# A change to a kernel

A Trainium2 kernel in raw Bass for eight cores. Each change is traced through the code before it is run; then its result is given, and at the end why.

## The inputs

From the reference program:

~~~python
kernel_name = 'mk_conv_preact_d2_conv_nhwc192_fe9032'
_drawn_inputs = setup_inputs
def setup_inputs(seed: int = 0):
    np.random.seed(seed)
    _w = jnp.asarray
    def _rec_inputs():
        import jax
        import jax.numpy as jnp
        _gk = jax.random.key(seed)
        x = -0.0003482 + 1 * jax.random.normal(jax.random.fold_in(_gk, 1), (4, 128, 192, 192), jnp.float32)
        return x
    x = _rec_inputs()
    def _L0_conv_setup():
        import jax, jax.numpy as jnp
        import numpy as np
        K_SIZE = 7
        key = jax.random.key(seed)
        k0, k1, k2, k3 = jax.random.split(key, 4)
        B, C, H, W = (4, 128, 192, 192)
        O, K = (128, K_SIZE)
        x = jax.random.normal(k0, (B, C, H, W), dtype=jnp.float32)
        offsets = jax.random.normal(k1, (B, K, H, W), dtype=jnp.float32) * 0.5
        tumor_center = jax.random.uniform(k2, (B, 2), dtype=jnp.float32) * H
        kernel_w = jax.random.normal(k3, (O * K, C), dtype=jnp.float32) / np.sqrt(C)
        kernel_b = jnp.zeros((O * K,), dtype=jnp.float32)
        return {'x': x, 'offsets': offsets, 'tumor_center': tumor_center, 'kernel_w': kernel_w, 'kernel_b': kernel_b}
    _L0_conv_all = _L0_conv_setup()
    _L0_conv_in = {k: v for k, v in _L0_conv_all.items() if k in ('offsets', 'tumor_center', 'kernel_w', 'kernel_b', )}
    del _L0_conv_all
    def _L1_conv_setup():
        import jax, jax.numpy as jnp
        import numpy as np
        K_SIZE = 7
        key = jax.random.key(seed)
        k0, k1, k2, k3 = jax.random.split(key, 4)
        B, C, H, W = (4, 128, 192, 192)
        O, K = (128, K_SIZE)
        x = jax.random.normal(k0, (B, C, H, W), dtype=jnp.float32)
        offsets = jax.random.normal(k1, (B, K, H, W), dtype=jnp.float32) * 0.5
        tumor_center = jax.random.uniform(k2, (B, 2), dtype=jnp.float32) * H
        kernel_w = jax.random.normal(k3, (O * K, C), dtype=jnp.float32) / np.sqrt(C)
        kernel_b = jnp.zeros((O * K,), dtype=jnp.float32)
        return {'x': x, 'offsets': offsets, 'tumor_center': tumor_center, 'kernel_w': kernel_w, 'kernel_b': kernel_b}
    _L1_conv_all = _L1_conv_setup()
    _L1_conv_in = {k: v for k, v in _L1_conv_all.items() if k in ('offsets', 'tumor_center', 'kernel_w', 'kernel_b', )}
    del _L1_conv_all
    return {
        "x": x,
        "L0_conv_offsets": _L0_conv_in["offsets"],
        "L0_conv_tumor_center": _L0_conv_in["tumor_center"],
        "L0_conv_kernel_w": _L0_conv_in["kernel_w"],
        "L0_conv_kernel_b": _L0_conv_in["kernel_b"],
        "L1_conv_offsets": _L1_conv_in["offsets"],
        "L1_conv_tumor_center": _L1_conv_in["tumor_center"],
        "L1_conv_kernel_w": _L1_conv_in["kernel_w"],
        "L1_conv_kernel_b": _L1_conv_in["kernel_b"],
    }
def setup_inputs(seed=0):
    import zlib
    import numpy as np
    out = dict(_drawn_inputs(seed))
    spreads = {'L0_conv_kernel_b': (0.0, 0.1), 'L1_conv_kernel_b': (0.0, 0.1)}
    factors = {}
    for name, (base, spread) in spreads.items():
        noise = np.random.default_rng([zlib.crc32(name.encode()), seed]).standard_normal(out[name].shape)
        drawn = base * np.exp(spread * noise) if base else spread * noise
        out[name] = jnp.asarray(drawn.astype(out[name].dtype))
    for name, factor in factors.items():
        out[name] = (out[name] * factor).astype(out[name].dtype)
    return out
~~~

## The kernel

This version passes the check below.

~~~python
from contextlib import ExitStack
import concourse.bass as bass
from concourse import mybir
F32 = mybir.dt.float32
F32R = mybir.dt.float32r
BF16 = mybir.dt.bfloat16
ALU = mybir.AluOpType
ACT = mybir.ActivationFunctionType
AX = mybir.AxisListType
CORES = 8
C = 128
TAPS = 7
ALL_GROUPS = 32
EPS = 1e-5
LAYERS = 2
ORDER = "00001001001100100111000011111111"
BATCHES = (((0, 1), ()), ((2,), ()), ((3,), ()), ((4,), (0, 1)), ((5, 6), ()),
           ((7,), (2, 3)), ((8, 9), (4,)), ((10, 11), (5, 6, 7)), ((12, 13, 14, 15), ()), ((), (8, 9, 10, 11)),
           ((), (12, 13, 14, 15)))
HI0_SLOTS = (-1, -1, 0, 0, 2, 3, 3, 4, 4, 6, 6, 9, 12, 14, 14, 16)
SQUARE0_SLOTS = (-1, -1, -1, 0, 1, 2, 3, 5, 7, 8, 10, 11, 12, 13, 15, 16)
SQUARE1_SLOTS = (1, 2, 3, 5, 6, 8, 9, 11, 17, 19, 19, 20, 23, 24, 24, 25)
HI1_ON_ACT = (14,)
HI1_AHEAD = 2
HI_RING = (6, 4)
LO_RING = 4
S_RING = 2
SPREAD = (0.5, 0.75)
ADD_BY_DMA = tuple(range(14))
DMA_ADD_BEHIND = 3
Y_RING = 4
W0_AFTER, W1_AFTER = 1, 2
WARM_UP = (14, 14)
W1_SLOT = 2
S_BANKS = 3
Z_BANKS = 2
UNITS = 2
STEPS = ("mean", "squared mean", "variance", "guarded variance", "inverse", "mean W 1", "kept inverse", "bias of s",
         "correction", "std", "beta")
WINDOW = 7
GAPS = 4
class Plan:
    def __init__(self, groups):
        self.jobs = [(int(layer), ORDER[:p].count(layer)) for p, layer in enumerate(ORDER)]
        assert sorted(self.jobs) == [(layer, g) for layer in range(LAYERS) for g in range(groups)]
        self.slot = {job: p for p, job in enumerate(self.jobs)}
        self.chain_of, self.column, self.chains, columns = {}, {}, [], 0
        for n, batch in enumerate(BATCHES):
            batch_jobs = [(layer, g) for layer in range(LAYERS) for g in batch[layer]]
            for job in batch_jobs:
                self.chain_of[job], self.column[job] = n, columns
                columns += 1
            first = min(self.slot[job] for job in batch_jobs)
            fed = max(max(HI0_SLOTS[g], SQUARE0_SLOTS[g]) if layer == 0 else SQUARE1_SLOTS[g]
                      for layer, g in batch_jobs)
            fed = max(fed, first - 1 - WINDOW)
            if n > 1:
                fed = max(fed, self.chains[-1][2][-1] // GAPS)
            start, gaps = GAPS * (fed + 1), GAPS * (first - fed - 1)
            assert n == 0 or fed < first - 1
            share = SPREAD[gaps > GAPS] * gaps / len(STEPS)
            self.chains.append((fed, first, [start + int(share * i) for i in range(len(STEPS))]))
        self.columns = columns
        self.act = {p: [] for p in range(-1, len(self.jobs))}
        for p, work in self.act.items():
            work += [("hi", 1, g) for g in HI1_ON_ACT if self.slot[1, g] == p + HI1_AHEAD]
            work += [("hi", 0, g) for g in range(groups) if HI0_SLOTS[g] == p]
            work += [("square", 0, g) for g in range(groups) if g > 0 and SQUARE0_SLOTS[g] == p]
            work += [("square", 1, g) for g in range(groups) if SQUARE1_SLOTS[g] == p]
        self.roots = {(p, i): [] for p in range(len(self.jobs)) for i in range(2)}
        for n, (_, first, gaps) in enumerate(self.chains):
            if n > 0:
                p = gaps[STEPS.index("guarded variance")] // GAPS
                self.roots[(p + 1, 0) if p + 1 < first else (p, 1)].append(n)
    def count(self, kind, layer, g):
        done = 0
        for p in sorted(self.act):
            for k, l, i in self.act[p]:
                done += k == kind
                if (k, l, i) == (kind, layer, g):
                    return done
        raise KeyError((kind, layer, g))
def build(nc, x, w0, b0, w1, b1, out):
    GROUPS, _, N = x.shape
    COUNT = C * N
    S_COLS = N // S_BANKS
    UNIT = N // UNITS
    Z_COLS = UNIT // Z_BANKS
    plan = Plan(GROUPS)
    jobs, slot, chains = plan.jobs, plan.slot, plan.chains
    assert UNITS == 2 and max(S_COLS, Z_COLS) <= 512 and S_COLS * S_BANKS == Z_COLS * Z_BANKS * UNITS == N
    ctx = ExitStack()
    with ctx:
        def sb(name, shape, dt=F32):
            return ctx.enter_context(nc.sbuf_tensor(name, shape, dt))
        def sem(name):
            return ctx.enter_context(nc.semaphore(name))
        x_sb = sb("x_sb", [C, GROUPS, N])
        x_hi = [sb(f"x_hi{l}", [C, HI_RING[l], N], F32R) for l in range(LAYERS)]
        x_lo = sb("x_lo", [C, LO_RING, N], F32R)
        s_sb = sb("s_sb", [C, S_RING, N])
        y_sb = sb("y_sb", [C, Y_RING, N])
        act_junk = sb("act_junk", [C, 2, N], BF16)
        dve_junk = sb("dve_junk", [C, N], BF16)
        x_sums = sb("x_sums", [C, 2, GROUPS])
        y_sum = sb("y_sum", [C, UNITS, GROUPS])
        x1_squares = sb("x1_squares", [C, GROUPS])
        mean = sb("mean", [C, plan.columns])
        squared_mean = sb("squared_mean", [C, plan.columns])
        mean_w = sb("mean_w", [C, plan.columns])
        var = sb("var", [C, plan.columns])
        squared_root = sb("squared_root", [C, plan.columns])
        root = sb("root", [C, plan.columns])
        inv_var = sb("inv_var", [C, plan.columns])
        s_bias = sb("s_bias", [C, plan.columns])
        beta = sb("beta", [C, plan.columns])
        w_in = sb("w_in", [C, LAYERS, TAPS * C])
        b_in = sb("b_in", [C, LAYERS, TAPS])
        w_sum = sb("w_sum", [C, LAYERS, C])
        w_row = sb("w_row", [C, LAYERS])
        b_sum = sb("b_sum", [C, LAYERS])
        wt1 = sb("wt1", [C, C])
        wt_hi = sb("wt_hi", [C, LAYERS, C], F32R)
        wt_lo = sb("wt_lo", [C, LAYERS, C], F32R)
        ones = sb("ones", [C, 512], F32R)
        averaging = sb("averaging", [C, C])
        ident = sb("ident", [C, C])
        s_ps = ctx.enter_context(nc.psum_tensor("s_ps", [C, S_BANKS, 512], F32))
        z_ps = ctx.enter_context(nc.psum_tensor("z_ps", [C, UNITS, Z_BANKS, 512], F32))
        stat_ps = ctx.enter_context(nc.psum_tensor("stat_ps", [C, 512], F32))
        turned = (z_ps[:, 0, 0, 0:C], s_ps[:, S_BANKS - 1, S_COLS:S_COLS + C])
        names = ("var", "inverse", "correction", "std")
        chain_ps = stat_ps[:, 64:64 + len(names) * 16].rearrange("p (i k) -> p i k", k=16)
        x_loaded = [sem(f"x_loaded{g}") for g in range(GROUPS)]
        w_loaded = [sem(f"w_loaded{l}") for l in range(LAYERS)]
        stored = sem("stored")
        ident_ready = sem("ident_ready")
        consts_ready = sem("consts_ready")
        w_summed = [sem(f"w_summed{l}") for l in range(LAYERS)]
        w_turned = sem("w_turned")
        w_hi_ready = sem("w_hi_ready")
        w_ready = sem("w_ready")
        hi_ready = sem("hi_ready")
        hi1_ready = sem("hi1_ready")
        first_lo_ready = sem("first_lo_ready")
        lo_ready = sem("lo_ready")
        squared = sem("squared")
        first_squared = sem("first_squared")
        sums_ready = sem("sums_ready")
        s_ready = sem("s_ready")
        prod_ready = sem("prod_ready")
        y_ready = sem("y_ready")
        added = sem("added")
        y_added = [sem(f"y_added{g}") for g in ADD_BY_DMA]
        stat_ready = sem("stat_ready")
        step_done = sem("step_done")
        root_ready = sem("root_ready")
        def wait(e, s, value):
            if value > 0:
                e.wait_ge(s, value)
        def wait_step(e, n, name):
            e.wait_ge(step_done, len(STEPS) * n + STEPS.index(name) + 1)
        def span(n, layer=None):
            first = sum(len(groups) for batch in BATCHES[:n] for groups in batch)
            k0, k1 = (len(groups) for groups in BATCHES[n])
            at, end = {None: (0, k0 + k1), 0: (0, k0), 1: (k0, k0 + k1)}[layer]
            return slice(first + at, first + end), slice(at, end)
        def hi_of(layer, g):
            return x_hi[layer][:, g % HI_RING[layer]]
        def wait_hi(e, layer, g):
            if layer == 1 and g not in HI1_ON_ACT:
                e.wait_ge(hi1_ready, g + 1 - sum(i < g for i in HI1_ON_ACT))
            else:
                e.wait_ge(hi_ready, plan.count("hi", layer, g))
        def wait_hi_free(e, layer, g):
            if g >= HI_RING[layer]:
                e.wait_ge(prod_ready, UNITS * (slot[layer, g - HI_RING[layer]] + 1))
        def by_dma(p):
            layer, g = jobs[p]
            return layer == 1 and g in ADD_BY_DMA
        def added_count(p, a):
            return sum(1 if a == 0 and q == p else UNITS for q in range(p + 1) if not by_dma(q))
        def wait_z_free(e, p, a):
            if p >= 0 and by_dma(p):
                e.wait_ge(y_ready, UNITS * p + a + 1)
            elif p >= 0:
                e.wait_ge(added, added_count(p, a))
        def unit_of(tile, a):
            return tile[:, UNIT * a:UNIT * (a + 1)].rearrange("p (k n) -> p k n", k=Z_BANKS)
        block = ctx.enter_context(nc.Block())
        @block.sync
        def _(sp):
            def load_w(l, w, b):
                sp.dma_start(w_in[:, l], w.rearrange("(o k) c -> o (k c)", k=TAPS)).then_inc(w_loaded[l], 16)
                sp.dma_start(b_in[:, l], b.rearrange("(o k) -> o k", k=TAPS)).then_inc(w_loaded[l], 16)
            for g in range(GROUPS):
                sp.dma_start(x_sb[:, g], x[g]).then_inc(x_loaded[g], 16)
                if g == W0_AFTER:
                    load_w(0, w0, b0)
                if g == W1_AFTER:
                    load_w(1, w1, b1)
            for g in range(GROUPS - 1):
                if g in ADD_BY_DMA:
                    sp.wait_ge(y_added[g], 16)
                else:
                    sp.wait_ge(added, added_count(slot[1, g], 1))
                sp.dma_start(out[g], x_sb[:, g]).then_inc(stored, 16)
            last = GROUPS - 1
            for a in range(UNITS):
                part = slice(UNIT * a, UNIT * (a + 1))
                sp.wait_ge(added, added_count(slot[1, last], a))
                sp.dma_start(out[last][:, part], x_sb[:, last, part]).then_inc(stored, 16)
            sp.wait_ge(stored, 16 * (GROUPS + UNITS - 1))
        @block.scalar
        def _(act):
            def weights_hi(l):
                nc.scalar.activation(wt_hi[:, l], turned[l], ACT.Copy).then_inc(w_hi_ready, 1)
            def split_hi(layer, g):
                wait_hi_free(act, layer, g)
                if layer == 0:
                    act.wait_ge(x_loaded[g], 16)
                    nc.scalar.activation(hi_of(0, g), x_sb[:, g], ACT.Copy,
                                         accum_out=x_sums[:, 0, g:g + 1]).then_inc(hi_ready, 1)
                else:
                    act.wait_ge(added, added_count(slot[0, g], 1))
                    nc.scalar.activation(hi_of(1, g), x_sb[:, g], ACT.Copy).then_inc(hi_ready, 1)
            def square(layer, g):
                n = plan.count("square", layer, g)
                if layer == 0:
                    act.wait_ge(x_loaded[g], 16)
                else:
                    act.wait_ge(added, added_count(slot[0, g], 1))
                wait(act, squared, n - 2)
                to = x_sums[:, 1, g:g + 1] if layer == 0 else x1_squares[:, g:g + 1]
                nc.scalar.activation(act_junk[:, n % 2], x_sb[:, g], ACT.Square,
                                     accum_out=to).then_inc(squared, 1)
            def take_root(n):
                of, _ = span(n)
                wait_step(act, n, "guarded variance")
                nc.scalar.activation(root[:, of], var[:, of], ACT.Sqrt).then_inc(root_ready, 1)
                act.wait_ge(root_ready, 2 * n + 1)
                nc.scalar.activation(squared_root[:, of], root[:, of], ACT.Square).then_inc(root_ready, 1)
            def scale_sums(p):
                layer, g = jobs[p]
                column = plan.column[layer, g]
                wait_step(act, plan.chain_of[layer, g], "bias of s")
                act.wait_ge(sums_ready, p + 1)
                wait(act, y_ready, UNITS * (p + 1 - S_RING))
                nc.scalar.activation(s_sb[:, p % S_RING].rearrange("p (k n) -> p k n", k=S_BANKS),
                                     s_ps[:, :, 0:S_COLS], ACT.Identity, scale=inv_var[:, column:column + 1],
                                     bias=s_bias[:, column:column + 1]).then_inc(s_ready, 1)
            nc.scalar.preload_act_table(ACT.Sqrt)
            for kind, layer, g in plan.act[-1]:
                if kind == "hi":
                    split_hi(layer, g)
                else:
                    square(layer, g)
            act.wait_ge(w_turned, 1)
            weights_hi(0)
            take_root(0)
            for p in range(len(jobs)):
                if p == W1_SLOT:
                    act.wait_ge(sums_ready, p + 1)
                    nc.scalar.activation(wt1[:], turned[1], ACT.Copy).then_inc(w_hi_ready, 1)
                    weights_hi(1)
                scale_sums(p)
                for n in plan.roots[p, 0]:
                    take_root(n)
                for kind, layer, g in plan.act[p]:
                    if kind == "hi":
                        split_hi(layer, g)
                    else:
                        square(layer, g)
                for n in plan.roots[p, 1]:
                    take_root(n)
        @block.gpsimd
        def _(pool):
            nc.gpsimd.memset(ident[:], 0.0).then_inc(ident_ready, 1)
            pool.wait_ge(ident_ready, 1)
            nc.gpsimd.affine_select(out=ident[:], in_=ident[:], compare_op=ALU.not_equal, fill=1.0, base=0,
                                    pattern=[[-1, C]], channel_multiplier=1).then_inc(ident_ready, 1)
            def add_by_dma(p):
                g = jobs[p][1]
                pool.wait_ge(y_ready, UNITS * (p + 1))
                nc.gpsimd.dma_start(x_sb[:, g], y_sb[:, g % Y_RING], accum_op=ALU.add).then_inc(y_added[g], 16)
            for p, (layer, g) in enumerate(jobs):
                if p >= DMA_ADD_BEHIND and by_dma(p - DMA_ADD_BEHIND):
                    add_by_dma(p - DMA_ADD_BEHIND)
                ahead = p + 1
                if ahead < len(jobs) and jobs[ahead][0] == 1 and jobs[ahead][1] not in HI1_ON_ACT:
                    nxt = jobs[ahead][1]
                    pool.wait_ge(added, added_count(slot[0, nxt], 1))
                    wait_hi_free(pool, 1, nxt)
                    nc.gpsimd.tensor_scalar(hi_of(1, nxt), x_sb[:, nxt], 1.0, 0.0, ALU.mult,
                                            ALU.add).then_inc(hi1_ready, 1)
                if p == W1_SLOT + 1:
                    pool.wait_ge(w_hi_ready, LAYERS + 1)
                    nc.gpsimd.tensor_tensor(wt_lo[:, 1], wt1[:], wt_hi[:, 1].bitcast(F32),
                                            ALU.subtract).then_inc(w_ready, 1)
                if p == 0:
                    continue
                wait_hi(pool, layer, g)
                wait(pool, prod_ready, UNITS * (p + 1 - LO_RING))
                nc.gpsimd.tensor_tensor(x_lo[:, p % LO_RING], x_sb[:, g], hi_of(layer, g).bitcast(F32),
                                        ALU.subtract).then_inc(lo_ready, 1)
            for p in range(len(jobs) - DMA_ADD_BEHIND, len(jobs)):
                if by_dma(p):
                    add_by_dma(p)
        @block.tensor
        def _(pe):
            def turn_weights(l):
                pe.wait_ge(w_summed[l], 1)
                nc.tensor.transpose(turned[l], w_sum[:, l], ident[:]).then_inc(w_turned, 1)
            def add_channels(n):
                wait(pe, step_done, len(STEPS) * n)
                k = sum(len(groups) for groups in BATCHES[n])
                (_, at0), (_, at1) = span(n, 0), span(n, 1)
                mean_and_sq = stat_ps[:, 0:2 * k].rearrange("p (j g) -> p j g", j=2)
                for layer, groups in enumerate(BATCHES[n]):
                    for g in groups:
                        if (layer, g) == (0, 0):
                            pe.wait_ge(first_squared, 1)
                        else:
                            pe.wait_ge(squared, plan.count("square", layer, g))
                    if groups and layer == 0:
                        of = slice(groups[0], groups[-1] + 1)
                        pe.wait_ge(hi_ready, plan.count("hi", 0, groups[-1]))
                        mm = nc.tensor.matmul(mean_and_sq[:, :, at0], averaging[:], x_sums[:, :, of], start=True,
                                              stop=True)
                    if groups and layer == 1:
                        of = slice(groups[0], groups[-1] + 1)
                        pe.wait_ge(y_ready, UNITS * (slot[0, groups[-1]] + 1))
                        sums = (x_sums[:, 0, of], y_sum[:, 0, of], y_sum[:, 1, of])
                        for i, part in enumerate(sums):
                            nc.tensor.matmul(mean_and_sq[:, 0, at1], averaging[:], part, start=i == 0,
                                             stop=i == len(sums) - 1)
                        mm = nc.tensor.matmul(mean_and_sq[:, 1, at1], averaging[:], x1_squares[:, of], start=True,
                                              stop=True)
                mm.then_inc(stat_ready, 1)
            def channel_sums(p):
                layer, g = jobs[p]
                if p == 0:
                    pe.wait_ge(first_lo_ready, 1)
                else:
                    pe.wait_ge(lo_ready, p)
                wait_hi(pe, layer, g)
                wait(pe, s_ready, p)
                if p == W1_SLOT:
                    turn_weights(1)
                for part, tile in enumerate((hi_of(layer, g), x_lo[:, p % LO_RING])):
                    for k in range(S_BANKS):
                        mm = nc.tensor.matmul(s_ps[:, k, 0:S_COLS], ones[:, 0:C], tile[:, S_COLS * k:S_COLS * (k + 1)],
                                              start=part == 0, stop=part == 1)
                mm.then_inc(sums_ready, 1)
            def products(p, a):
                layer, g = jobs[p]
                hi, lo = hi_of(layer, g), x_lo[:, p % LO_RING]
                pe.wait_ge(w_ready, layer + 1)
                wait_z_free(pe, p - 1, a)
                terms = ((wt_hi, hi), (wt_hi, lo), (wt_lo, hi))
                for n, (wt, tile) in enumerate(terms):
                    for k in range(Z_BANKS):
                        mm = nc.tensor.matmul(z_ps[:, a, k, 0:Z_COLS], wt[:, layer], unit_of(tile, a)[:, k],
                                              start=n == 0, stop=n == len(terms) - 1)
                mm.then_inc(prod_ready, 1)
            def warm_up(count):
                for _ in range(count):
                    nc.tensor.matmul(z_ps[:, 1, 1], ones[:, 0:C], ones[:], start=True, stop=True)
            pe.wait_ge(consts_ready, 2)
            warm_up(WARM_UP[0])
            channel_sums(0)
            pe.wait_ge(ident_ready, 2)
            turn_weights(0)
            add_channels(0)
            for n, chain in enumerate(chains):
                if n > 0 and chain[0] < 0:
                    add_channels(n)
            warm_up(WARM_UP[1])
            for p in range(len(jobs)):
                products(p, 0)
                if p + 1 < len(jobs):
                    channel_sums(p + 1)
                products(p, 1)
                for n, chain in enumerate(chains):
                    if n > 0 and chain[0] == p:
                        add_channels(n)
        @block.vector
        def _(dve):
            def sum_taps(l):
                dve.wait_ge(w_loaded[l], 32)
                nc.vector.tensor_reduce(w_sum[:, l], w_in[:, l].rearrange("p (k c) -> p c k", k=TAPS), AX.X,
                                        ALU.add).then_inc(w_summed[l], 1)
                nc.vector.tensor_reduce(b_sum[:, l:l + 1], b_in[:, l], AX.X, ALU.add).then_inc(w_summed[l], 1)
                dve.wait_ge(w_summed[l], 1)
                nc.vector.tensor_reduce(w_row[:, l:l + 1], w_sum[:, l], AX.X, ALU.add).then_inc(w_summed[l], 1)
            def weights_lo():
                dve.wait_ge(w_hi_ready, 1)
                nc.vector.tensor_tensor(wt_lo[:, 0], turned[0], wt_hi[:, 0].bitcast(F32),
                                        ALU.subtract).then_inc(w_ready, 1)
            def step(n, i):
                name = STEPS[i]
                of, at = span(n)
                k = at.stop
                mean_ps, mean_sq = stat_ps[:, 0:k], stat_ps[:, k:2 * k]
                ps = {key: chain_ps[:, j, 0:k] for j, key in enumerate(names)}
                if name == "mean":
                    dve.wait_ge(stat_ready, n + 1)
                    op = nc.vector.tensor_copy(mean[:, of], mean_ps)
                if name == "squared mean":
                    wait_step(dve, n, "mean")
                    op = nc.vector.tensor_tensor(squared_mean[:, of], mean_ps, mean[:, of], ALU.mult)
                if name == "variance":
                    wait_step(dve, n, "squared mean")
                    op = nc.vector.tensor_tensor(ps["var"], mean_sq, squared_mean[:, of], ALU.subtract)
                if name == "guarded variance":
                    wait_step(dve, n, "variance")
                    op = nc.vector.tensor_scalar(var[:, of], ps["var"], 0.0, EPS, ALU.max, ALU.add)
                if name == "inverse":
                    wait_step(dve, n, "guarded variance")
                    op = nc.vector.reciprocal(ps["inverse"], var[:, of])
                if name == "mean W 1":
                    for l in range(LAYERS):
                        if BATCHES[n][l]:
                            to, part = span(n, l)
                            dve.wait_ge(w_summed[l], 3)
                            op = nc.vector.tensor_scalar(mean_w[:, to], stat_ps[:, part], w_row[:, l:l + 1], None, ALU.mult)
                if name == "kept inverse":
                    wait_step(dve, n, "inverse")
                    op = nc.vector.tensor_copy(inv_var[:, of], ps["inverse"])
                if name == "bias of s":
                    wait_step(dve, n, "inverse")
                    op = nc.vector.scalar_tensor_tensor(out=s_bias[:, of], in0=ps["inverse"], scalar=-float(C),
                                                        in1=mean[:, of], op0=ALU.mult, op1=ALU.mult)
                if name == "correction":
                    wait_step(dve, n, "inverse")
                    dve.wait_ge(root_ready, 2 * (n + 1))
                    op = nc.vector.scalar_tensor_tensor(out=ps["correction"], in0=ps["inverse"], scalar=-0.5,
                                                        in1=squared_root[:, of], op0=ALU.mult, op1=ALU.mult)
                if name == "std":
                    wait_step(dve, n, "correction")
                    op = nc.vector.scalar_tensor_tensor(out=ps["std"], in0=ps["correction"], scalar=1.5,
                                                        in1=root[:, of], op0=ALU.add, op1=ALU.mult)
                if name == "beta":
                    wait_step(dve, n, "std")
                    for l in range(LAYERS):
                        if BATCHES[n][l]:
                            to, part = span(n, l)
                            op = nc.vector.scalar_tensor_tensor(
                                out=beta[:, to], in0=chain_ps[:, names.index("std"), part],
                                scalar=b_sum[:, l:l + 1], in1=mean_w[:, to], op0=ALU.mult, op1=ALU.subtract)
                op.then_inc(step_done, 1)
            def steps_due(gap):
                for n, (_, _, gaps) in enumerate(chains):
                    for i in range(len(STEPS)):
                        if n > 0 and gaps[i] == gap:
                            step(n, i)
            def multiply(p, a):
                layer, g = jobs[p]
                column = plan.column[layer, g]
                dve.wait_ge(s_ready, p + 1)
                dve.wait_ge(prod_ready, UNITS * p + a + 1)
                z = to = z_ps[:, a, :, 0:Z_COLS]
                if by_dma(p):
                    if g >= Y_RING:
                        dve.wait_ge(y_added[g - Y_RING], 16)
                    to = unit_of(y_sb[:, g % Y_RING], a)
                nc.vector.scalar_tensor_tensor(out=to, in0=z, scalar=beta[:, column:column + 1],
                                               in1=unit_of(s_sb[:, p % S_RING], a), op0=ALU.add, op1=ALU.mult,
                                               accum_out=None if layer else y_sum[:, a, g:g + 1]).then_inc(y_ready, 1)
            def add(p, a):
                layer, g = jobs[p]
                dve.wait_ge(y_ready, UNITS * p + a + 1)
                z, xs = z_ps[:, a, :, 0:Z_COLS], unit_of(x_sb[:, g], a)
                nc.vector.tensor_tensor(xs, z, xs, ALU.add).then_inc(added, 1)
            nc.vector.memset(ones[:].bitcast(F32), 1.0).then_inc(consts_ready, 1)
            nc.vector.memset(averaging[:], 1.0 / COUNT).then_inc(consts_ready, 1)
            dve.wait_ge(x_loaded[0], 16)
            nc.vector.scalar_tensor_tensor(out=dve_junk[:], in0=x_sb[:, 0], scalar=1.0, in1=x_sb[:, 0],
                                           op0=ALU.mult, op1=ALU.mult,
                                           accum_out=x_sums[:, 1, 0:1]).then_inc(first_squared, 1)
            wait_hi(dve, *jobs[0])
            nc.vector.tensor_tensor(x_lo[:, 0], x_sb[:, 0], hi_of(0, 0).bitcast(F32),
                                    ALU.subtract).then_inc(first_lo_ready, 1)
            sum_taps(0)
            for i in range(len(STEPS)):
                if STEPS[i] == "correction":
                    weights_lo()
                step(0, i)
            sum_taps(1)
            for p, (layer, g) in enumerate(jobs):
                wait_step(dve, plan.chain_of[layer, g], "beta")
                for a in range(UNITS):
                    multiply(p, a)
                    steps_due(GAPS * p + 2 * a)
                    if not by_dma(p):
                        add(p, a)
                    steps_due(GAPS * p + 2 * a + 1)
def kernel(x, L0_conv_offsets, L0_conv_tumor_center, L0_conv_kernel_w, L0_conv_kernel_b,
           L1_conv_offsets, L1_conv_tumor_center, L1_conv_kernel_w, L1_conv_kernel_b):
    import numpy as np
    import concourse.bacc as bacc
    from concourse.bass_utils import run_bass_kernel_spmd
    x = np.asarray(x)
    B, _, H, W = x.shape
    per_image = CORES // B
    groups, gw = ALL_GROUPS // per_image, W // ALL_GROUPS
    shared = {"w0": L0_conv_kernel_w, "b0": L0_conv_kernel_b, "w1": L1_conv_kernel_w, "b1": L1_conv_kernel_b}
    shared = {n: np.ascontiguousarray(a) for n, a in shared.items()}
    cut = x.reshape(B, C, H, per_image, groups, gw).transpose(0, 3, 4, 1, 2, 5)
    cut = np.ascontiguousarray(cut).reshape(CORES, groups, C, H * gw)
    nc = bacc.Bacc("TRN2", target_bir_lowering=False, num_devices=1, dynamic_dma_scratch_size=4096)
    arrays = {"x": cut[0], **shared}
    aps = [nc.dram_tensor(n, a.shape, mybir.dt.from_np(a.dtype), kind="ExternalInput").ap() for n, a in arrays.items()]
    out = nc.dram_tensor("out", cut[0].shape, mybir.dt.from_np(x.dtype), kind="ExternalOutput").ap()
    build(nc, *aps, out)
    run = run_bass_kernel_spmd(nc, [{"x": cut[i], **shared} for i in range(CORES)], core_ids=list(range(CORES)))
    joined = np.stack([run.results[i]["out"] for i in range(CORES)])
    joined = joined.reshape(B, per_image, groups, C, H, gw).transpose(0, 3, 4, 1, 2, 5)
    return np.ascontiguousarray(joined).reshape(B, C, H, W)
~~~

## The check

Each version is built for the chip and then run in the instruction-level simulator with its race detector on. The run must end, and the outputs must be finite and agree with the reference within bounds. A version can fail by a data race, a semaphore race, a deadlock, NaN or inf, wrong values, a read of memory that it has not written, or a refusal by the build. The simulator fills memory that was never written with NaN and refuses most reads of bytes that still belong to an earlier tile.

## Change 1, to the kernel above

~~~diff
--- before.py
+++ after.py
@@ -20,15 +20,15 @@
 HI0_SLOTS = (-1, -1, 0, 0, 2, 3, 3, 4, 4, 6, 6, 9, 12, 14, 14, 16)
 SQUARE0_SLOTS = (-1, -1, -1, 0, 1, 2, 3, 5, 7, 8, 10, 11, 12, 13, 15, 16)
 SQUARE1_SLOTS = (1, 2, 3, 5, 6, 8, 9, 11, 17, 19, 19, 20, 23, 24, 24, 25)
-HI1_ON_ACT = (14,)
+HI1_ON_ACT = ()
+UNSPLIT = (11, 13, 15)
+POOL_ADDS = (11, 13)
+Y_RING = 2
 HI1_AHEAD = 2
 HI_RING = (6, 4)
 LO_RING = 4
 S_RING = 2
 SPREAD = (0.5, 0.75)
-ADD_BY_DMA = tuple(range(14))
-DMA_ADD_BEHIND = 3
-Y_RING = 4
 W0_AFTER, W1_AFTER = 1, 2
 WARM_UP = (14, 14)
 W1_SLOT = 2
@@ -124,6 +124,7 @@
         wt_lo = sb("wt_lo", [C, LAYERS, C], F32R)
         ones = sb("ones", [C, 512], F32R)
         averaging = sb("averaging", [C, C])
+        whole_ones = sb("whole_ones", [C, C])
         ident = sb("ident", [C, C])
         s_ps = ctx.enter_context(nc.psum_tensor("s_ps", [C, S_BANKS, 512], F32))
         z_ps = ctx.enter_context(nc.psum_tensor("z_ps", [C, UNITS, Z_BANKS, 512], F32))
@@ -151,7 +152,7 @@
         prod_ready = sem("prod_ready")
         y_ready = sem("y_ready")
         added = sem("added")
-        y_added = [sem(f"y_added{g}") for g in ADD_BY_DMA]
+        pool_added = sem("pool_added")
         stat_ready = sem("stat_ready")
         step_done = sem("step_done")
         root_ready = sem("root_ready")
@@ -169,19 +170,24 @@
             return x_hi[layer][:, g % HI_RING[layer]]
         def wait_hi(e, layer, g):
             if layer == 1 and g not in HI1_ON_ACT:
-                e.wait_ge(hi1_ready, g + 1 - sum(i < g for i in HI1_ON_ACT))
+                e.wait_ge(hi1_ready, g + 1 - sum(i < g for i in UNSPLIT))
             else:
                 e.wait_ge(hi_ready, plan.count("hi", layer, g))
         def wait_hi_free(e, layer, g):
             if g >= HI_RING[layer]:
                 e.wait_ge(prod_ready, UNITS * (slot[layer, g - HI_RING[layer]] + 1))
-        def by_dma(p):
+        def unsplit(p):
             layer, g = jobs[p]
-            return layer == 1 and g in ADD_BY_DMA
+            return layer == 1 and g in UNSPLIT
+        def on_pool(p):
+            layer, g = jobs[p]
+            return layer == 1 and g in POOL_ADDS
         def added_count(p, a):
-            return sum(1 if a == 0 and q == p else UNITS for q in range(p + 1) if not by_dma(q))
+            return sum(1 if a == 0 and q == p else UNITS for q in range(p + 1) if not on_pool(q))
+        def lo_count(p):
+            return sum(not unsplit(q) for q in range(1, p + 1))
         def wait_z_free(e, p, a):
-            if p >= 0 and by_dma(p):
+            if p >= 0 and on_pool(p):
                 e.wait_ge(y_ready, UNITS * p + a + 1)
             elif p >= 0:
                 e.wait_ge(added, added_count(p, a))
@@ -200,8 +206,8 @@
                 if g == W1_AFTER:
                     load_w(1, w1, b1)
             for g in range(GROUPS - 1):
-                if g in ADD_BY_DMA:
-                    sp.wait_ge(y_added[g], 16)
+                if g in POOL_ADDS:
+                    sp.wait_ge(pool_added, UNITS * (POOL_ADDS.index(g) + 1))
                 else:
                     sp.wait_ge(added, added_count(slot[1, g], 1))
                 sp.dma_start(out[g], x_sb[:, g]).then_inc(stored, 16)
@@ -279,15 +285,16 @@
             pool.wait_ge(ident_ready, 1)
             nc.gpsimd.affine_select(out=ident[:], in_=ident[:], compare_op=ALU.not_equal, fill=1.0, base=0,
                                     pattern=[[-1, C]], channel_multiplier=1).then_inc(ident_ready, 1)
-            def add_by_dma(p):
+            def add_on_pool(p):
                 g = jobs[p][1]
-                pool.wait_ge(y_ready, UNITS * (p + 1))
-                nc.gpsimd.dma_start(x_sb[:, g], y_sb[:, g % Y_RING], accum_op=ALU.add).then_inc(y_added[g], 16)
+                for a in range(UNITS):
+                    pool.wait_ge(y_ready, UNITS * p + a + 1)
+                    part = slice(UNIT * a, UNIT * (a + 1))
+                    nc.gpsimd.tensor_tensor(x_sb[:, g, part], x_sb[:, g, part], y_sb[:, POOL_ADDS.index(g) % Y_RING, part],
+                                            ALU.add).then_inc(pool_added, 1)
             for p, (layer, g) in enumerate(jobs):
-                if p >= DMA_ADD_BEHIND and by_dma(p - DMA_ADD_BEHIND):
-                    add_by_dma(p - DMA_ADD_BEHIND)
                 ahead = p + 1
-                if ahead < len(jobs) and jobs[ahead][0] == 1 and jobs[ahead][1] not in HI1_ON_ACT:
+                if ahead < len(jobs) and jobs[ahead][0] == 1 and not unsplit(ahead):
                     nxt = jobs[ahead][1]
                     pool.wait_ge(added, added_count(slot[0, nxt], 1))
                     wait_hi_free(pool, 1, nxt)
@@ -297,15 +304,14 @@
                     pool.wait_ge(w_hi_ready, LAYERS + 1)
                     nc.gpsimd.tensor_tensor(wt_lo[:, 1], wt1[:], wt_hi[:, 1].bitcast(F32),
                                             ALU.subtract).then_inc(w_ready, 1)
-                if p == 0:
+                if p > 0 and on_pool(p - 1):
+                    add_on_pool(p - 1)
+                if p == 0 or unsplit(p):
                     continue
                 wait_hi(pool, layer, g)
                 wait(pool, prod_ready, UNITS * (p + 1 - LO_RING))
                 nc.gpsimd.tensor_tensor(x_lo[:, p % LO_RING], x_sb[:, g], hi_of(layer, g).bitcast(F32),
                                         ALU.subtract).then_inc(lo_ready, 1)
-            for p in range(len(jobs) - DMA_ADD_BEHIND, len(jobs)):
-                if by_dma(p):
-                    add_by_dma(p)
         @block.tensor
         def _(pe):
             def turn_weights(l):
@@ -339,10 +345,18 @@
                 mm.then_inc(stat_ready, 1)
             def channel_sums(p):
                 layer, g = jobs[p]
+                if unsplit(p):
+                    pe.wait_ge(added, added_count(slot[0, g], 1))
+                    wait(pe, s_ready, p)
+                    for k in range(S_BANKS):
+                        mm = nc.tensor.matmul(s_ps[:, k, 0:S_COLS], whole_ones[:], x_sb[:, g, S_COLS * k:S_COLS * (k + 1)],
+                                              start=True, stop=True)
+                    mm.then_inc(sums_ready, 1)
+                    return
                 if p == 0:
                     pe.wait_ge(first_lo_ready, 1)
                 else:
-                    pe.wait_ge(lo_ready, p)
+                    pe.wait_ge(lo_ready, lo_count(p))
                 wait_hi(pe, layer, g)
                 wait(pe, s_ready, p)
                 if p == W1_SLOT:
@@ -357,6 +371,12 @@
                 hi, lo = hi_of(layer, g), x_lo[:, p % LO_RING]
                 pe.wait_ge(w_ready, layer + 1)
                 wait_z_free(pe, p - 1, a)
+                if unsplit(p):
+                    for k in range(Z_BANKS):
+                        mm = nc.tensor.matmul(z_ps[:, a, k, 0:Z_COLS], wt1[:], unit_of(x_sb[:, g], a)[:, k], start=True,
+                                              stop=True)
+                    mm.then_inc(prod_ready, 1)
+                    return
                 terms = ((wt_hi, hi), (wt_hi, lo), (wt_lo, hi))
                 for n, (wt, tile) in enumerate(terms):
                     for k in range(Z_BANKS):
@@ -366,7 +386,7 @@
             def warm_up(count):
                 for _ in range(count):
                     nc.tensor.matmul(z_ps[:, 1, 1], ones[:, 0:C], ones[:], start=True, stop=True)
-            pe.wait_ge(consts_ready, 2)
+            pe.wait_ge(consts_ready, 3)
             warm_up(WARM_UP[0])
             channel_sums(0)
             pe.wait_ge(ident_ready, 2)
@@ -460,10 +480,8 @@
                 dve.wait_ge(s_ready, p + 1)
                 dve.wait_ge(prod_ready, UNITS * p + a + 1)
                 z = to = z_ps[:, a, :, 0:Z_COLS]
-                if by_dma(p):
-                    if g >= Y_RING:
-                        dve.wait_ge(y_added[g - Y_RING], 16)
-                    to = unit_of(y_sb[:, g % Y_RING], a)
+                if on_pool(p):
+                    to = unit_of(y_sb[:, POOL_ADDS.index(g) % Y_RING], a)
                 nc.vector.scalar_tensor_tensor(out=to, in0=z, scalar=beta[:, column:column + 1],
                                                in1=unit_of(s_sb[:, p % S_RING], a), op0=ALU.add, op1=ALU.mult,
                                                accum_out=None if layer else y_sum[:, a, g:g + 1]).then_inc(y_ready, 1)
@@ -474,6 +492,7 @@
                 nc.vector.tensor_tensor(xs, z, xs, ALU.add).then_inc(added, 1)
             nc.vector.memset(ones[:].bitcast(F32), 1.0).then_inc(consts_ready, 1)
             nc.vector.memset(averaging[:], 1.0 / COUNT).then_inc(consts_ready, 1)
+            nc.vector.memset(whole_ones[:], 1.0).then_inc(consts_ready, 1)
             dve.wait_ge(x_loaded[0], 16)
             nc.vector.scalar_tensor_tensor(out=dve_junk[:], in0=x_sb[:, 0], scalar=1.0, in1=x_sb[:, 0],
                                            op0=ALU.mult, op1=ALU.mult,
@@ -492,7 +511,7 @@
                 for a in range(UNITS):
                     multiply(p, a)
                     steps_due(GAPS * p + 2 * a)
-                    if not by_dma(p):
+                    if not on_pool(p):
                         add(p, a)
                     steps_due(GAPS * p + 2 * a + 1)
 def kernel(x, L0_conv_offsets, L0_conv_tumor_center, L0_conv_kernel_w, L0_conv_kernel_b,
~~~

### Trace

1. Hunks in order.
 - Constants: `HI1_ON_ACT = ()`, `UNSPLIT = (11, 13, 15)`, `POOL_ADDS = (11, 13)`, `Y_RING = 2`. The DMA-add constants go.
 - `whole_ones` is added, 512 B per partition. `y_sb` shrinks with the ring.
 - The semaphores `y_added` become one `pool_added`.
 - Helpers: the `wait_hi` count, `unsplit`, `on_pool`, `added_count`, `lo_count`, `wait_z_free`.
 - Sync: stores of groups 11 and 13 wait on `pool_added`, the others on `added`.
 - Pool: `add_on_pool(p - 1)` replaces the accumulate DMA. It sits before the `x_lo` subtraction of slot p. Unsplit slots get no hi and no lo.
 - PE: fp32 matmuls in `channel_sums` and `products` for unsplit slots; `consts_ready` wait 3.
 - DVE: `multiply` writes `y_sb` only for Pool slots, `add` runs for all others, and a third memset is added.

2. Numbers. N = 192 * 6 = 1152, UNIT = 576, S_COLS = 384, Z_COLS = 288. From `ORDER`, layer 1 sits in slots 4, 7, 10, 11, 14, 17, 18, 19 (g 0..7) and 24..31 (g 8..15). So g 11 is slot 27, g 12 slot 28, g 13 slot 29, g 14 slot 30 and g 15 slot 31.

3. Space and constants. `y_sb` falls from 4 to 2 tiles of 4608 B while `whole_ones` adds 512 B, so SBUF use falls. `whole_ones` is written by the third DVE memset, and PE opens with `pe.wait_ge(consts_ready, 3)`, which covers every later PE read.

4. Are the fp32 matmuls legal and fed? `wt1` and `x_sb` are both F32 in SBUF, 288 or 384 moving columns, each output inside one 2 KiB bank. `wt1` is written by ACT with `.then_inc(w_hi_ready, 1)`. Pool waits `LAYERS + 1` = 3 on that semaphore before its `w_ready` increment, and PE waits `w_ready` 2 for layer 1. The read is ordered after the write.

5. Hi counts. Is `g + 1 - sum(i < g for i in UNSPLIT)` right for g = 12? It gives 13 - 1 = 12; Pool's hi tiles up to there are g 0..10 and 12, which is 12. For g = 14: 15 - 2 = 13, with g 0..10, 12 and 14 giving 13. For g = 0: 1. With `HI1_ON_ACT` empty, `hi_ready` counts only layer 0 and `plan.count` follows it. Ring reuse for g = 12 waits on the products of g 8, `prod_ready` 2 * 25 = 50, issued by PE in slot 24. The counts hold.

6. Lo counts. `lo_count(26)` = 26, `lo_count(28)` = 27, `lo_count(30)` = 28. Pool increments `lo_ready` once for each split slot from 1, so the 27th increment belongs to slot 28.

7. Layer-1 adds on DVE, first trip, slot 4 (g 0). `multiply(4, 0)` writes z in place, `add` waits `y_ready` 9, then writes `x_sb` unit 0. The Pool readers of `x_sb[:, 0]` finished before `lo_ready` 4, which PE waited on before the sums and products; the multiply waits on `prod_ready` 9. The ACT square of g 0 precedes its chain, whose beta the DVE waits on. PE's next write of unit a, in slot 5, waits `added_count(4, a)`, 9 for a = 0 and 10 for a = 1. All `added` increments come from the DVE queue, which the Trainium skill's PSUM page calls strict FIFO. No open pair here.

8. Unsplit slot reads against the add, last trip, slot 31. `add(31, 0)` writes unit 0 while `products(31, 1)` may still read unit 1: disjoint columns. `channel_sums(31)` read the whole tile, but the multiply waits `s_ready` 32, which follows `sums_ready` 32. Closed. `y_sb` uses slot 0 for g 11 and slot 1 for g 13, each once, so no reuse wait is needed.

9. Pool add, slot 27. At Pool's trip p = 28:
 - `ahead` = 29 is unsplit, so no hi is made.
 - `if p > 0 and on_pool(p - 1)` holds, so `add_on_pool(27)` comes next.
 - It runs `pool.wait_ge(y_ready, UNITS * p + a + 1)` with 55, then with 56.
 - Only then does the subtraction for slot 28 follow, with `.then_inc(lo_ready, 1)`, the 27th increment.

 Can `y_ready` reach 56 before `lo_ready` reaches 27?

10. The DVE side. The 56th `y_ready` increment is `multiply(27, 1)`, which does `dve.wait_ge(prod_ready, UNITS * p + a + 1)` = 56. That 56th `prod_ready` increment comes from `products(27, 1)`.

11. The PE side. In trip p = 27 the program order is `products(p, 0)`, then `channel_sums(p + 1)`, then `products(p, 1)`. `channel_sums(28)` is a split slot (g 12), so it takes the ordinary path with `pe.wait_ge(lo_ready, lo_count(p))` = 27. That wait stands in PE's stream ahead of `products(27, 1)`. The Trainium skill's tensor engine page gives matmuls as starting and completing in program order, with only weight loads pulled forward, so nothing lets those products pass.

12. The cycle is therefore: PE at `lo_ready` 27 needs Pool's lo of slot 28; Pool is at `y_ready` 56; DVE is at `prod_ready` 56; PE has not reached that product. Could another increment open it? `lo_ready` is incremented only by Pool's subtraction and has 26 by then. `y_ready` comes only from `multiply`, 55 at most. `prod_ready` comes only from `products`, 55 at most. None opens it. The removed code issued the DMA add three slots behind, when the later products were already past; the new one is one slot behind.

13. Is the same true of slot 29? Pool trip 30 would wait `y_ready` 60 before lo of slot 30, while PE needs `lo_ready` 28 before `products(29, 1)`. The same cycle, never reached.

14. Does anything stop the run earlier? Slots 0..26 have no Pool add and no unsplit tile. PE's `channel_sums(27)` waits `added_count` of slot[0, 11] = 16, which is 34, long past. Hi of slot 28 is made in Pool trip 27, whose `prod_ready` wait of 50 is met. ACT's layer-1 squares wait for `added` counts of earlier DVE work, such as 2 for g 0. The chain schedule keeps its slots. Stores of groups 0..10 wait on `added` and touch tiles no longer written. No earlier fault is found.

15. Weighing. The cycle of steps 9 to 12 rests on program order in three queues and on exact counts, so it holds on every schedule. The forecast is a hang in slot 27, with PE, Pool and DVE waiting on each other and the last stores never issued. The new accesses in steps 4, 7 and 8 close and would not fail first.

Verdict before the run: it deadlocks (chance of passing: 2 in 100).

### Result

The version deadlocked.

~~~text
DeadlockException: Deadlock detected!
simulate(): machine quiescent with 7 timeline(s) still parked — deadlock:
  Core 0: DVE waits for PE, PE waits for PL, PL waits for DVE.
  Core 0: DVE is stuck at I-2027 (TensorScalarPtr, kernel.py:485): prod_ready (Sem134) is 55 and must be >= 56. PE I-1370 (Matmult, kernel.py:376) would add 1, but comes 9 instructions after I-1360, where PE is stuck; 8 more instructions would add to it.
  Core 0: PE is stuck at I-1360 (EventSemaphore, just before kernel.py:366): lo_ready (Sem129) is 26 and must be >= 27. PL I-540 (TensorTensor, kernel.py:313) would add 1, but comes 2 instructions after I-537, where PL is stuck; 1 more instruction would add to it.
  Core 0: PL is stuck at I-537 (TensorTensor, kernel.py:293): y_ready (Sem135) is 55 and must be >= 56. DVE I-2027 (TensorScalarPtr, kernel.py:485) would add 1, but DVE is stuck at it; 8 more instructions would add to it.
  Core 0: ACT is stuck at I-404 (EventSemaphore, just before kernel.py:255): sums_ready (Sem132) is 28 and must be >= 29. PE I-1366 (Matmult, kernel.py:366) would add 1, but comes 6 instructions after I-1360, where PE is stuck; 3 more instructions would add to it.
  Core 0: SP is stuck at I-95 (DMACopy, kernel.py:213): pool_added (Sem137) is 1 and must be >= 2. PL I-537 (TensorTensor, kernel.py:293) would add 1, but PL is stuck at it; 2 more instructions would add to it.
~~~

## Trying a fix

Steps 9 to 12 found it: Pool's y_ready 56 in add_on_pool(27), DVE's prod_ready 56 and PE's lo_ready 27 form the reported cycle. The repair puts slot 28's lo increment before add_on_pool(27); placing the add after the subtraction also mends step 13's slot 29.

~~~diff
--- before.py
+++ after.py
@@ -305,6 +305,4 @@
                     nc.gpsimd.tensor_tensor(wt_lo[:, 1], wt1[:], wt_hi[:, 1].bitcast(F32),
                                             ALU.subtract).then_inc(w_ready, 1)
-                if p > 0 and on_pool(p - 1):
-                    add_on_pool(p - 1)
                 if p == 0 or unsplit(p):
                     continue
@@ -313,4 +311,6 @@
                 nc.gpsimd.tensor_tensor(x_lo[:, p % LO_RING], x_sb[:, g], hi_of(layer, g).bitcast(F32),
                                         ALU.subtract).then_inc(lo_ready, 1)
+                if on_pool(p - 1):
+                    add_on_pool(p - 1)
         @block.tensor
         def _(pe):
~~~

Lo of slot 28 needs only prod_ready 50 and lo of slot 30 only 54, so PE passes both channel_sums before Pool waits for y_ready 56 or 60. The adds still run: slots 28 and 30 are split, so the continue skips neither. Counts, space and accesses stay unchanged. Hi of slot 30 follows the add of slot 27, which no longer needs it. The remaining risk is a fault in the late slots that the hang hid; none is found. Chance of passing: 92 in 100.

The patched version passed the check.

The run confirms that the new order ends and passes the check; the patched version was not run on a chip. The patch cures the fault and keeps both Pool adds, but each now starts after the next lo tile. Putting `channel_sums(p + 1)` behind `products(p, 1)` would also break the cycle (not tried). "needs only prod_ready 50" is false: `wait_hi` also asks `hi1_ready` 12, and for slot 30 13. Nor must PE pass `channel_sums` before Pool waits: only Pool's `lo_ready` increment comes before its wait, and PE can pass while Pool waits. The add of slot 27 never needed the hi of slot 30, so "no longer needs it" is wrong; it needed the lo of slot 28.

## Why change 1 failed

The rule comes from the code's waits: in an in-order queue, an increment that the awaited producer itself needs must come before the wait. Before the change, `DMA_ADD_BEHIND = 3` kept it: each wait of a DMA add came after the subtractions that PE needed to finish that add's slot.

A chip would hang too (not run): the cycle consists of semaphore waits. The Trainium skill's page on debugging hangs lists an unsatisfiable set of waits as a cause of hangs.

The trace in hindsight. The forecast was right, by the reported cause, and steps 9 to 12 decided it. One remark in step 12 is false: with the DMA add three slots behind, the later products need not have been past when Pool reached its wait; the later subtractions were, and that was enough. The message bears out step 14: the run reached slot 27 with nothing stopping it earlier. Step 13's second cycle at slot 29 was never reached; it recounts correctly from the code, and the patched version does not have it. The patched version's pass under the race detector agrees with the closures of steps 4, 7 and 8 in the simulator only.

To carry over. When an in-order engine takes over work that waits on slot q's last result, check whether it still owes an increment, here the one for the lo tile of slot q + 1, that the producer waits for before finishing slot q. If it does, that increment must come first in its program, or the producer's wait for it must move behind slot q's last result.
